# A change to a kernel

A Trainium2 kernel in raw Bass. Each change is traced through the code before it is run; then its result is given, and at the end why.

## The inputs

From the reference program:

~~~python
kernel_name = 'mk_adj_resnorm_d4_adj_r2_0f46ea'
~~~

The reference program's inputs, by name, type and shape:

~~~text
x: float32 [32, 256, 128]
adj: float32 [256, 256]
L0_gnn_bias_in: float32 [256, 128]
L0_gnn_bias_out: float32 [256, 128]
L0_gnn_gate_w_in: float32 [128, 1]
L0_gnn_gate_b_in: float32 [256, 1]
L0_gnn_gate_w_out: float32 [128, 1]
L0_gnn_gate_b_out: float32 [256, 1]
L0_gnn_loop_gate: float32 [128, 1]
L1_gnn_W1: float32 [256, 128]
L1_gnn_b1: float32 [256]
L1_gnn_g1: float32 [256]
L1_gnn_be1: float32 [256]
L1_gnn_W2: float32 [128, 256]
L1_gnn_b2: float32 [128]
L1_gnn_g2: float32 [128]
L1_gnn_be2: float32 [128]
L2_gnn_W: float32 [128, 128]
L2_gnn_a: float32 [256, 1]
L3_gnn_Wg0: float32 [128, 128]
L3_gnn_bg0: float32 [128]
L3_gnn_Wg1: float32 [128, 128]
L3_gnn_bg1: float32 [128]
L3_gnn_Wih: float32 [4, 512, 128]
L3_gnn_Whh: float32 [4, 512, 128]
L3_gnn_bih: float32 [4, 512]
L3_gnn_bhh: float32 [4, 512]
~~~

## The kernel

This version passes the check below. Parts that the changes do not touch are left out, as marked.

~~~python
from collections import namedtuple
from contextlib import ExitStack
import concourse.bass as bass
import numpy as np
from concourse import mybir
from concourse.alu_op_type import AluOpType as ALU
F32 = mybir.dt.float32
ACT = mybir.ActivationFunctionType
AX = mybir.AxisListType
P = 128
BATCH, NODES, FEAT = 32, 256, 128
NC = NODES // P
GB = 4
GROUPS = BATCH // GB
TILES = NC * GB
COLS = GB * NODES
HID = 256
HC = HID // P
BANK = 512
SKIPS = 4
NX = 4
EPS = 1e-5
SLOPE = 0.2
MASKED = -1e30
STEPS = [(1, 0, 0, NODES // 2), (1, 0, NODES // 2, NODES // 2)]
for _p in range(2, SKIPS + 1):
    STEPS += [(_p, _s, 0, NODES // _p) for _s in range(_p)]
NSTEP = len(STEPS)
I, F, G, O = range(4)
# ... lines 30 to 35 left out
NGATE = len(GATE_AT)
FORGETS = [sum(STEPS[j][1] > 0 for j in range(k)) for k in range(NSTEP + 1)]
LAST_BEFORE = {p: max(k for k in range(NSTEP) if STEPS[k][0] < p) for p in range(2, SKIPS + 1)}
EARLY = {}
_at = 0
for _name, _n in (("GW", 4), ("GBI", NC * GB * 4), ("BIO", 2 * NC * P)):
# ... lines 42 to 44 left out
LATER = {}
_at = 0
for _name, _n in (("bih", 16), ("bhh", 16), ("b1", 2), ("g1", 2), ("be1", 2), ("b2", 1), ("g2", 1), ("be2", 1),
                  ("AR", P + 1), ("WTR", P), ("W1T", HID), ("W2T", HC * P), ("WX", P + 1), ("WG", 2 * P), ("BG1", P), ("bg0", 1)):
# ... lines 49 to 51 left out
Front = namedtuple("Front", "PA PB AB X2 X2T MS E1 E2 WH Z Z2 kk1 kk2 MX ZM MM EB S4 RD")
def build(nc, x, xt, adj, early_in, later_in, lstm_w, out):
    ctx = ExitStack()
    with ctx:
        def sb(name, shape):
            return ctx.enter_context(nc.sbuf_tensor(name, [P] + shape, F32))
        def sem(name):
            return ctx.enter_context(nc.semaphore(name))
        def reach(eng, s, n):
            if isinstance(n, int) and n <= 0:
                return
            eng.wait_ge(s, n)
        X1 = sb("X1", [GROUPS, TILES * P])
        HB = sb("HB", [HC, GROUPS * COLS])
        O2T = HB[:, 0, :]
        late = HB[:, 1, :].rearrange("p (k n) -> p k n", k=4)
        MS, E1, E2 = (late[:, k, :].rearrange("p (t n) -> p t n", n=NODES) for k in range(3))
        HS = late[:, 3, 0:2 * BANK].rearrange("p (k n) -> p k n", k=2)
        ZF = late[:, 3, 2 * BANK:4 * BANK]
        AN = late[:, 0, 0:BANK].rearrange("p (c n) -> p c n", c=NC)
        DGS = late[:, 2, 0:P]
        four = sb("four", [NX, TILES * P])
        XIN = four
        Z2 = four[:, 0]
        OUT = four[:, 2:4]
        one_a = sb("one_a", [COLS])
        one_b = sb("one_b", [COLS])
        AG = S0T = one_b
        one_c = sb("one_c", [COLS])
        U = one_c
        one_d = sb("one_d", [COLS])
        H0T = one_d
        V = [one_d, one_a]
        Z = sb("Z", [TILES * P])
# ... lines 86 to 91 stand in the diff
        raw_f = raw[:]
        XT = raw[:].rearrange("p (k r) n -> p k (r n)", k=NX)
        TG = [raw_f[:, q, :] for q in range(4)]
        TC, CA, CF, CELL = (raw_f[:, 4 + q, :] for q in range(4))
        WT = sb("WT", [2, SKIPS * 4, P])
        ident = sb("ident", [P])
        AD = sb("AD", [2, NC, NODES])
        ADJ, ADJT = AD[:, 0], AD[:, 1]
        AHT = sb("AHT", [NC, NODES])
        SUMS = sb("SUMS", [NODES])
        ones = sb("ones", [P])
        NEG = sb("NEG", [NC, NODES])
        early = sb("early", [NEARLY])
        later = sb("later", [NLATER])
        def first(name):
            at, n = EARLY[name]
            return early[:, at:at + n]
        def rest(name):
            at, n = LATER[name]
            return later[:, at:at + n]
        GW = first("GW")
        GBI = first("GBI")
        BIO = first("BIO").rearrange("p (k c d) -> p k c d", k=2, c=NC)
        AR, WTR, W1T, WX = rest("AR"), rest("WTR"), rest("W1T"), rest("WX")
        W2T = rest("W2T").rearrange("p (c d) -> p c d", c=HC)
        WG = rest("WG").rearrange("p (k d) -> p k d", k=2)
        BG1 = rest("BG1")
        WA2 = sb("WA2", [P])
        BL = sb("BL", [SKIPS, 4])
        deg = sb("deg", [4, NC])
        dinv = sb("dinv", [NC])
        pw = sb("pw", [8])
        GZ = sb("GZ", [TILES, 4])
        GT = sb("GT", [TILES, 4])
        GG = [sb(f"GG{k}", [TILES, 4]) for k in range(2)]
        GS = [sb(f"GS{k}", [TILES]) for k in range(2)]
        ST1 = sb("ST1", [HC, GROUPS * 2, 6])
        ST2 = sb("ST2", [GROUPS * 2, 6])
        BN = sb("BN", [8, HC])
        BNM = sb("BNM", [HC, 2])
# ... lines 132 to 140 left out
        PA = ctx.enter_context(nc.psum_tensor("PA", [P, 2 * BANK], F32))
        PB = ctx.enter_context(nc.psum_tensor("PB", [P, 2 * BANK], F32))
        QQ = ctx.enter_context(nc.psum_tensor("QQ", [P, 4 * BANK], F32))
        Q = [QQ[:, k * BANK:(k + 1) * BANK] for k in range(4)]
        def banks(a, b):
            return [b[:, 0:BANK], b[:, BANK:], a[:, 0:BANK], a[:, BANK:]]
        def tiles(buf, n):
            return buf.rearrange("p (t n) -> p t n", n=n)
        QA, QB = QQ[:, 0:2 * BANK], QQ[:, 2 * BANK:]
        spare = raw[:].rearrange("p k n -> p (k n)")
        flat = four[:].rearrange("p k n -> p (k n)")
        fronts = [
            Front(PA, PB, banks(PA, PB), X2, one_a, MS, E1, E2, WH, Z, Z2, 0, 1, MX[0], ZM[0], MM[0], EB[0], S4[0], RD[0]),
            Front(QA, QB, banks(QA, QB), spare[:, 0:COLS], one_c, tiles(spare[:, COLS:3 * COLS], NODES),
                  tiles(late[:, 3, :], NODES), tiles(HT[:].rearrange("p k n -> p (k n)"), NODES),
                  tiles(flat[:, 2 * COLS:2 * COLS + TILES * (P + 2)], P + 2), four[:, 1], four[:, 1], 2, 2,
# ... lines 157 to 159 left out
        def before(g):
            return 0 if g == 1 else g
        (adj_in, early_ok, later_ok, lstm_in, sent0, sent1,
         ident0, ident_ok, exponent_ok, zero_ok, masks_ok) = (sem(n) for n in (
             "adj_in", "early_ok", "later_ok", "lstm_in", "sent0", "sent1", "ident0", "ident_ok", "exponent_ok", "zero_ok", "masks_ok"))
        x_in = [sem(f"x_in{k}") for k in range(NX)]
        xt_in = [sem(f"xt_in{k}") for k in range(NX)]
        sent = [sent0, sent1]
        setup_pe, setup_dve, setup_step, deg_ok, dinv_ok = (
# ... lines 169 to 176 stand in the diff
        bn_step, bn_var, bn_rstd, bn_ok = (sem(n) for n in ("bn_step", "bn_var", "bn_rstd", "bn_ok"))
        act_ok, out2_ps, out2_ok, out2_st = (sem(n) for n in ("act_ok", "out2_ps", "out2_ok", "out2_st"))
        (yt_ok, y_ps, z1_ok, x2t_ps, x2t_ok, s2_ps, wh_ps, wh_ok, max_ok, s4_ok, eb_a, eb_b, eb_ok, lin_ok, exps_ok,
         e_ok, et_ps, pt_ok, att_ps, rd_ok, z2_ok, sp_ps, sp_ok, y0_ps, y0_ok, h0_ok, y1_ps,
         y1_ok, h1_ps, h1_ok, ht_ps, zf_ok) = (sem(n) for n in (
             "yt_ok", "y_ps", "z1_ok", "x2t_ps", "x2t_ok", "s2_ps", "wh_ps", "wh_ok", "max_ok", "s4_ok", "eb_a",
             "eb_b", "eb_ok", "lin_ok", "exps_ok", "e_ok", "et_ps", "pt_ok", "att_ps", "rd_ok", "z2_ok", "sp_ps",
             "sp_ok", "y0_ps", "y0_ok", "h0_ok", "y1_ps", "y1_ok", "h1_ps", "h1_ok", "ht_ps",
             "zf_ok"))
        g_ps, g_ok, ca_ok, cf_ok, cell_ok, tc_ok, h_ok = (
            sem(n) for n in ("g_ps", "g_ok", "ca_ok", "cf_ok", "cell_ok", "tc_ok", "h_ok"))
        def tile(buf, c, b):
            t = c * GB + b
            return buf[:, t * P:(t + 1) * P]
        def tile_of(buf, g, c, b):
            at = (c * GB + b) * P
            return buf[:, g, at:at + P]
        def turned(buf, c, b):
            at = b * NODES + c * P
            return buf[:, at:at + P]
        ORDER = [(c, b) for c in range(NC) for b in range(GB)]
        def col(name, k=0, n=1):
            at = LATER[name][0] + k
            return later[:, at:at + n]
        def steps_view(buf, k):
            nw = STEPS[k][3]
            return buf[:, 0:nw * GB].rearrange("p (w b) -> p w b", b=GB)
# ... lines 204 to 207 left out
        def by_batch(buf):
            return buf.rearrange("p (n b) -> p b n", b=GB)
# ... lines 210 to 212 left out
        def upto(n):
            return min(n, GROUPS)
        def slots(slot):
            for s in range(2, GROUPS + 3):
                slot(s, s % 2, s < GROUPS, 1 <= s < GROUPS + 1, 2 <= s < GROUPS + 2, s >= 3)
        block = ctx.enter_context(nc.Block())
        @block.sync
        def _(sp):
            def load_xt(g):
                sp.dma_start(XT[:, g % NX], xt[g]).then_inc(xt_in[g % NX], 16)
            def load_x(g):
                sp.dma_start(XIN[:, g % NX], x[g]).then_inc(x_in[g % NX], 16)
            sp.dma_start(early[:], early_in).then_inc(early_ok, 16)
            load_xt(0)
# ... lines 227 to 234 stand in the diff
            for g in range(NX, GROUPS):
                sp.wait_ge(gate_ps, g - NX + 1)
                load_xt(g)
                sp.wait_ge(mix3, g - NX + 1)
                load_x(g)
            sp.dma_start(WT[:], lstm_w).then_inc(lstm_in, 16)
            def store(g, par):
                sp.wait_ge(ln[3]["out"], TILES * (g + 1))
                sp.dma_start(out[g], OUT[:, par]).then_inc(sent[par], 16)
            with sp.Fori(0, GROUPS // 2) as i:
                for par in range(2):
                    store(i * 2 + par, par)
            for par in range(2):
                sp.wait_ge(sent[par], 16 * GROUPS // 2)
        @block.gpsimd
        def _(pool):
            pool.memset(ident[:], 0.0).then_inc(ident0, 1)
            pool.wait_ge(ident0, 1)
            pool.affine_select(out=ident[:], in_=ident[:], compare_op=ALU.not_equal, fill=1.0, base=0,
# ... lines 254 to 296 stand in the diff
                pool.tensor_tensor(BN[:, 1 + 3 * k, 0:n], BN[:, 3 * k, 0:n], pw[:, 0:n], ALU.pow).then_inc(bn_rstd, 1)
            pool.wait_ge(yt_ok, 1)
            def scaled(g):
                if g >= GROUPS:
                    return
                o2 = O2T[:, g * COLS:(g + 1) * COLS]
                pool.tensor_scalar(o2, o2, BN[:, 4, 0:1], BN[:, 5, 0:1], ALU.mult, ALU.add).then_inc(yt_ok, 1)
            def tail(g, par):
                rstd(3, 2, g)
                pool.wait_ge(ln[3]["rstd"], g + 1)
                reach(pool, sent[par], (g - par) * 8)
                for t in range(TILES):
                    pool.tensor_scalar(OUT[:, par, t * P:(t + 1) * P], ZF[:, t * P:(t + 1) * P], MEAN[2][:, t:t + 1],
                                       RSD[2][:, t:t + 1], ALU.add, ALU.mult).then_inc(ln[3]["out"], 1)
            def weights(g):
                f = front(g)
                for b in range(GB):
                    pool.wait_ge(lin_ok, GB * g + b + 1)
                    reach(pool, et_ps, GB * before(g))
                    pool.tensor_tensor(f.E1[:, b:TILES:GB], f.E2[:, b:TILES:GB], f.MS[:, 2 * b:2 * b + 2], ALU.add).then_inc(e_ok, 1)
            def slot(s, par, A, B, L, T):
                if A:
                    rstd(1, 0, s)
                if T:
                    tail(s - 3, 1 - par)
                if A:
                    weights(s)
                    scaled(s + 2)
                    rstd(2, 1, s)
            scaled(1)
            rstd(1, 0, 0)
            rstd(1, 2, 1)
            scaled(2)
            scaled(3)
            weights(0)
            weights(1)
            rstd(2, 1, 0)
            rstd(2, 2, 1)
# ... lines 335 to 353 stand in the diff
                    pe.wait_ge(early_ok, 16)
                reach(pe, gate_z, g)
                for c, b in ORDER:
                    at = (c * GB + b) * 4
                    mm = pe.matmul(Q[3][:, at:at + 4], turned(XT[:, g % NX], c, b), GW, start=True, stop=True)
                mm.then_inc(gate_ps, 1)
            def neighbours(g):
                pe.wait_ge(x_in[g % NX], 16 * (g // NX + 1))
                reach(pe, mix1, TILES * g)
                for n in range(NC):
                    for m in range(NC):
                        mm = pe.matmul(PB[:, n * BANK:(n + 1) * BANK], ADJT[:, m, n * P:(n + 1) * P],
# ... lines 366 to 376 stand in the diff
                mm.then_inc(agg1_ps, 1)
            def widen(g):
                pe.wait_ge(agg1_ok, g + 1)
                for r in range(4):
# ... lines 381 to 393 stand in the diff
                    neighbours(g)
                spread(g - 1)
                if g + 2 < GROUPS:
                    gates(g + 2)
# ... lines 398 to 405 stand in the diff
                                       start=(h == 0), stop=(h == HC - 1))
                    mm.then_inc(out2_ps, 1)
            for g in range(GROUPS):
                output1(g)
            def a_residual(g):
                pe.wait_ge(yt_ok, g + 1)
                reach(pe, z2_ok, TILES * before(g))
                for c, b in ORDER:
                    at = g * COLS + b * NODES + c * P
                    mm = pe.transpose(tile(front(g).PA, c, b), O2T[:, at:at + P], ident[:])
                mm.then_inc(y_ps, 1)
            def a_turn(g):
                pe.wait_ge(ln[1]["out"], TILES * (g + 1))
                reach(pe, sp_ok, before(g))
                for c, b in ORDER:
                    mm = pe.transpose(turned(front(g).PA, c, b), tile(front(g).X2, c, b), ident[:])
                mm.then_inc(x2t_ps, 1)
            def a_scores(g):
                pe.wait_ge(x2t_ok, g + 1)
                reach(pe, y0_ok, before(g))
                f = front(g)
                for q in range(2):
                    mm = pe.matmul(f.PB[:, q * BANK:(q + 1) * BANK], WA2[:], f.X2T[:, q * BANK:(q + 1) * BANK],
                                   start=True, stop=True)
                mm.then_inc(s2_ps, 1)
            def a_project(g, c):
                if c:
                    pe.wait_ge(wh_ok, NC * g + c)
                for b in range(GB):
                    mm = pe.matmul(front(g).PA[:, b * NODES:b * NODES + P + 1], turned(front(g).X2T, c, b), WX, start=True, stop=True)
                mm.then_inc(wh_ps, 1)
            def a_turn_e(g):
                f = front(g)
                for b in range(GB):
                    pe.wait_ge(exps_ok, GB * g + b + 1)
                    if b == 0:
                        pe.wait_ge(max_ok, TILES * (g + 1))
                        reach(pe, y1_ok, before(g))
                    if b == 2:
                        pe.wait_ge(wh_ok, NC * (g + 1))
                        reach(pe, h1_ok, before(g))
                    for c in range(NC):
                        for m in range(NC):
                            at = m * NODES + c * P
                            mm = pe.transpose(f.AB[b][:, at:at + P], f.E1[:, c * GB + b, m * P:(m + 1) * P], ident[:])
                    mm.then_inc(et_ps, 1)
            def a_attend(g, batches):
                f = front(g)
                for b in batches:
                    pe.wait_ge(pt_ok, GB * g + b + 1)
                    for c in range(NC):
                        for m in range(NC):
                            mm = pe.matmul(f.AB[b][:, c * NODES:c * NODES + P + 2],
# ... lines 459 to 461 left out
            def a_spread0(g):
                pe.wait_ge(ln[2]["out"], TILES * (g + 1))
                pe.wait_ge(z1_ok, upto(g + 2))
                for b in range(GB):
                    for m in range(NC):
                        mm = pe.matmul(PA[:, b * NODES:(b + 1) * NODES], tile_of(X1, g, m, b), ADJT[:, m, :],
# ... lines 468 to 513 left out
            def t_turn(g, par):
                pe.wait_ge(h_ok, NSTEP * (g + 1))
                pe.wait_ge(z2_ok, upto(g + 3) * TILES)
                reach(pe, y1_ok, upto(g + 2)) if g + 3 >= GROUPS else None
                for c, b in ORDER:
                    mm = pe.transpose(tile(PB, c, b), by_batch(HT[:, par])[:, b, c * P:(c + 1) * P], ident[:])
# ... lines 520 to 568 left out
            a_turn_e(1)
            a_spread0(0)
            a_weigh0(0)
            a_attend(1, range(GB))
            a_weigh1(0)
            a_spread1(0)
            pe.wait_ge(lstm_in, 16)
            slots(slot)
        @block.scalar
# ... lines 578 to 584 stand in the diff
                act.wait_ge(gate_z, g + 1)
                act.activation(GT[:], GZ[:], ACT.Tanh, scale=0.5).then_inc(gate_t, 1)
            def loops(g):
                act.wait_ge(gate_g, g + 1)
                reach(act, both_ok, g)
                act.wait_ge(x_in[g % NX], 16 * (g // NX + 1))
                for c, b in ORDER:
# ... lines 592 to 597 stand in the diff
                act.activation(AG[:], PA[:], ACT.Copy).then_inc(agg1_ok, 1)
                for r in range(4):
# ... lines 600 to 622 stand in the diff
                act.activation(front(g).X2T[:], front(g).PA[:], ACT.Copy).then_inc(x2t_ok, 1)
            def a_projected(g, c):
                act.wait_ge(wh_ps, NC * g + c + 1)
                reach(act, att_ps, GB * before(g))
                reach(act, eb_ok, before(g))
                act.activation(front(g).WH[:, c * GB:(c + 1) * GB, 0:P + 1],
                               front(g).PA[:].rearrange("p (b n) -> p b n", b=GB)[:, :, 0:P + 1], ACT.Copy).then_inc(wh_ok, 1)
            def a_lin(g, batches):
                act.wait_ge(s4_ok, g + 1)
                act.wait_ge(max_ok, TILES * (g + 1))
                reach(act, e_ok, GB * before(g))
                f = front(g)
                for b in batches:
                    for c in range(NC):
                        t = c * GB + b
                        e = act.activation(f.E2[:, t], f.MS[:, 2 * b + c], ACT.Relu, bias=f.S4[:, t:t + 1], scale=4.0)
                    e.then_inc(lin_ok, 1)
            def a_exps(g, batches):
                act.wait_ge(eb_ok, g + 1)
                f = front(g)
                for b in batches:
                    act.wait_ge(e_ok, GB * g + b + 1)
                    for c in range(NC):
                        t = c * GB + b
                        e = act.activation(f.E1[:, t], f.E1[:, t], ACT.Exp, bias=f.EB[:, t:t + 1], scale=SLOPE)
                    e.then_inc(exps_ok, 1)
            def a_spread(g):
                act.wait_ge(sp_ps, g + 1)
                reach(act, y0_ps, g)
                act.activation(S0T[:], PA[:], ACT.Copy).then_inc(sp_ok, 1)
# ... lines 653 to 655 left out
            def lstm(g, k):
# ... lines 657 to 659 left out
                for q in gates_of(k):
                    act.wait_ge(g_ps, NGATE * g + GATE_AT[k, q] + 1)
                    reach(act, h_ok, j)
                    act.activation(TG[q][:, 0:n], Q[q][:, 0:n], ACT.Tanh, scale=0.5 if q == G else 0.25,
                                   bias=BL[:, p - 1, q:q + 1]).then_inc(g_ok, 1)
                act.wait_ge(cell_ok, j + 1)
                act.activation(TC[:, 0:n], CELL[:, 0:n], ACT.Tanh, scale=0.5).then_inc(tc_ok, 1)
            def slot(s, par, A, B, L, T):
# ... lines 668 to 670 left out
                norm_apply(2, front(s - 1).kk2, front(s - 1).Z2, X1[:, s - 1], s - 1) if B else None
# ... lines 672 to 692 left out
            norm_apply(1, 0, Z, X2, 0)
            a_turned(0)
            norm_apply(1, 2, front(1).Z, front(1).X2, 1)
# ... lines 696 to 704 left out
            norm_apply(2, 1, Z2, X1[:, 0], 0)
# ... lines 706 to 709 left out
        def _(dve):
            count = [0]
            def done(ins):
                count[0] += 1
                ins.then_inc(setup_step, 1)
                dve.wait_ge(setup_step, count[0])
            def gate_sum(g):
                dve.wait_ge(gate_ps, g + 1)
                if g == 0:
                    dve.wait_ge(early_ok, 16)
                reach(dve, gate_t, g)
                dve.tensor_tensor(GZ[:].rearrange("p t q -> p (t q)"), Q[3][:, 0:TILES * 4],
                                  GBI, ALU.add).then_inc(gate_z, 1)
# ... lines 723 to 728 stand in the diff
                dve.tensor_tensor(GS[g % 2][:], GG[g % 2][:, :, 0], GG[g % 2][:, :, 1], ALU.add).then_inc(gate_s, 1)
            dve.memset(WH[:], 1.0).then_inc(zero_ok, 1)
# ... lines 731 to 736 stand in the diff
                s = slice(c * P, (c + 1) * P)
                done(dve.tensor_tensor_reduce(DGS, ADJ[:, c, s], ident[:], 1.0, 0.0, ALU.mult, ALU.add, deg[:, 2, c:c + 1]))
            done(dve.tensor_reduce(deg[:, 0, :], ADJ, AX.X, ALU.add))
            done(dve.tensor_reduce(deg[:, 1, :], ADJT, AX.X, ALU.add))
            dve.tensor_tensor(deg[:, 0, :], deg[:, 0, :], deg[:, 1, :], ALU.add).then_inc(deg_ok, 1)
# ... lines 742 to 754 stand in the diff
                if c == 0:
                    done(diag)
# ... lines 757 to 773 stand in the diff
                dve.wait_ge(ln[k]["stats"], TILES * (g + 1))
                dve.tensor_tensor(SUM[kk][:], STL[kk][:, :, 1:3], STL[kk][:, :, 4:6], ALU.add).then_inc(ln[k]["sum"], 1)
                dve.tensor_tensor(DIF[kk][:], STL[kk][:, :, 1], STL[kk][:, :, 4], ALU.subtract).then_inc(ln[k]["dif"], 1)
                dve.wait_ge(ln[k]["dif"], g + 1)
                dve.tensor_tensor(SQD[kk][:], DIF[kk][:], DIF[kk][:], ALU.mult).then_inc(ln[k]["sqd"], 1)
                dve.wait_ge(ln[k]["sum"], g + 1)
                dve.tensor_scalar(MEAN[kk][:], SUM[kk][:, :, 0], -0.5, None, ALU.mult).then_inc(ln[k]["mean"], 1)
                dve.wait_ge(ln[k]["sqd"], g + 1)
                dve.scalar_tensor_tensor(out=SQD[kk][:], in0=SQD[kk][:], scalar=P / 4.0, in1=SUM[kk][:, :, 1],
                                         op0=ALU.mult, op1=ALU.add).then_inc(ln[k]["m2"], 1)
                dve.wait_ge(ln[k]["m2"], g + 1)
                dve.tensor_scalar(VAR[kk][:], SQD[kk][:], 1.0 / P, EPS, ALU.mult, ALU.add).then_inc(ln[k]["var"], 1)
            def norm_apply(k, kk, z, to, g):
                dve.wait_ge(ln[k]["rstd"], g + 1)
                for t in range(TILES):
# ... lines 789 to 822 stand in the diff
                step[0] += 1
                ins.then_inc(bn_step, 1)
                dve.wait_ge(bn_step, step[0])
            def batch_norm(k, stats, n, bias, gamma, beta):
                var, rs, sh = BN[:, 3 * k, 0:n], BN[:, 3 * k + 1, 0:n], BN[:, 3 * k + 2, 0:n]
# ... lines 828 to 835 stand in the diff
                then(dve.tensor_tensor(sh, sh, rs, ALU.mult))
                dve.tensor_tensor(sh, sh, beta, ALU.add).then_inc(bn_ok, 1)
            dve.wait_ge(hid_st, 4 * GROUPS)
            batch_norm(0, [ST1[:, h].rearrange("p a s -> p (a s)") for h in range(HC)], HC,
                       col("b1", 0, 2), col("g1", 0, 2), col("be1", 0, 2))
            for g in range(GROUPS):
                for q in range(2):
# ... lines 843 to 849 stand in the diff
            o2 = O2T[:, 0:COLS]
            dve.tensor_scalar(o2, o2, BN[:, 4, 0:1], BN[:, 5, 0:1], ALU.mult, ALU.add).then_inc(yt_ok, 1)
            def a_sum1(g):
                dve.wait_ge(y_ps, g + 1)
                f = front(g)
                dve.tensor_tensor(f.Z[:], f.PA[:], X1[:, g, :], ALU.add).then_inc(z1_ok, 1)
                dve.wait_ge(z1_ok, g + 1)
                norm_stats(1, f.kk1, f.Z, g)
            def a_max(g):
                dve.wait_ge(s2_ps, g + 1)
                reach(dve, att_ps, GB * before(g))
                f = front(g)
                for b in range(GB):
                    for c in range(NC):
                        t = c * GB + b
                        dve.tensor_tensor_reduce(f.MS[:, 2 * b + c], f.PB[:, b * NODES:(b + 1) * NODES], NEG[:, c], 1.0, -3e38,
                                                 ALU.add, ALU.max, f.MX[:, t:t + 1]).then_inc(max_ok, 1)
            def a_bias(g):
# ... lines 868 to 871 left out
                reach(dve, lin_ok, GB * before(g))
                dve.tensor_scalar(f.S4[:], s1, 4.0, None, ALU.mult).then_inc(s4_ok, 1)
                dve.tensor_tensor(f.ZM[:], f.MX[:], s1, ALU.add).then_inc(eb_a, 1)
                dve.wait_ge(eb_a, g + 1)
                dve.scalar_tensor_tensor(out=f.MM[:], in0=f.ZM[:], scalar=SLOPE, in1=f.ZM[:], op0=ALU.mult, op1=ALU.max).then_inc(eb_b, 1)
                dve.wait_ge(eb_b, g + 1)
                reach(dve, exps_ok, GB * before(g))
                dve.scalar_tensor_tensor(out=f.EB[:], in0=s1, scalar=SLOPE, in1=f.MM[:], op0=ALU.mult,
# ... lines 880 to 885 left out
            def a_sum2(g):
                f = front(g)
                for b in range(GB):
# ... lines 889 to 891 left out
                    for c in range(NC):
                        dve.scalar_tensor_tensor(out=tile(f.Z2, c, b), in0=f.AB[b][:, c * NODES:c * NODES + P],
                                                 scalar=f.RD[:, 2 * b + c:2 * b + c + 1], in1=tile(f.X2, c, b),
                                                 op0=ALU.mult, op1=ALU.add).then_inc(z2_ok, 1)
            def a_norm2(g):
                dve.wait_ge(z2_ok, TILES * (g + 1))
                norm_stats(2, front(g).kk2, front(g).Z2, g)
            def a_biased0(g):
                dve.wait_ge(y0_ps, g + 1)
                reach(dve, y1_ps, g)
                dve.scalar_tensor_tensor(out=H0T[:].rearrange("p (b n) -> p b n", b=GB),
                                         in0=SUMS[:].unsqueeze(1).broadcast_to([P, GB, NODES]), scalar=rest("bg0"),
                                         in1=PB[:].rearrange("p (b n) -> p b n", b=GB),
                                         op0=ALU.mult, op1=ALU.add).then_inc(y0_ok, 1)
            def a_biased1(g):
                dve.wait_ge(y1_ps, g + 1)
                reach(dve, h1_ps, g)
                dve.tensor_tensor(Y[:].rearrange("p (t d) -> p t d", d=P), PB[:].rearrange("p (t d) -> p t d", d=P),
                                  BG1.unsqueeze(1).broadcast_to([P, TILES, P]), ALU.add).then_inc(y1_ok, 1)
            def a_hidden(g, par):
                dve.wait_ge(h1_ps, g + 1)
                reach(dve, ht_ps, g - 1)
                dve.tensor_scalar(by_batch(HT[:, par]), PA[:].rearrange("p (b n) -> p b n", b=GB), 0.0, 2.0,
                                  ALU.max, ALU.mult).then_inc(h1_ok, 1)
            def lstm(g, par, k):
# ... lines 917 to 919 left out
                gate = NGATE * g
                dve.wait_ge(g_ok, gate + GATE_AT[k, G] + 1)
                target = CELL if s == 0 else CA
                reach(dve, tc_ok, j) if s == 0 else None
                dve.scalar_tensor_tensor(out=target[:, 0:n], in0=TG[I][:, 0:n], scalar=1.0, in1=TG[G][:, 0:n],
                                         op0=ALU.add, op1=ALU.mult).then_inc(cell_ok if s == 0 else ca_ok, 1)
                if s > 0:
                    f = FORGETS[NSTEP] * g + FORGETS[k] + 1
                    dve.wait_ge(g_ok, gate + GATE_AT[k, F] + 1)
                    dve.wait_ge(cell_ok, j)
                    dve.scalar_tensor_tensor(out=CF[:, 0:n], in0=TG[F][:, 0:n], scalar=1.0, in1=CELL[:, 0:n],
                                             op0=ALU.add, op1=ALU.mult).then_inc(cf_ok, 1)
                    dve.wait_ge(ca_ok, f)
                    dve.wait_ge(cf_ok, f)
                    dve.scalar_tensor_tensor(out=CELL[:, 0:n], in0=CF[:, 0:n], scalar=0.5, in1=CA[:, 0:n],
                                             op0=ALU.mult, op1=ALU.add).then_inc(cell_ok, 1)
                dve.wait_ge(g_ok, gate + GATE_AT[k, O] + 1)
# ... lines 937 to 941 left out
                dve.scalar_tensor_tensor(out=to, in0=steps_view(TG[O], k), scalar=1.0, in1=steps_view(TC, k),
                                         op0=ALU.add, op1=ALU.mult).then_inc(h_ok, 1)
            def t_sum(g):
                dve.wait_ge(ht_ps, g + 1)
                reach(dve, ln[3]["out"], TILES * g)
                dve.scalar_tensor_tensor(out=ZF[:], in0=PB[:], scalar=0.5, in1=X1[:, g, :], op0=ALU.mult,
                                         op1=ALU.add).then_inc(zf_ok, 1)
# ... lines 949 to 1036 left out
~~~

## The check

Each version is built for the chip and then run in the instruction-level simulator with its race detector on. The run must end, and the outputs must be finite and agree with the reference within bounds. A version can fail by a data race, a semaphore race, a deadlock, NaN or inf, wrong values, a read of memory that it has not written, or a refusal by the build. The simulator fills memory that was never written with NaN and refuses most reads of bytes that still belong to an earlier tile.

## Change 1, to the kernel above

~~~diff
--- before.py
+++ after.py
@@ -86,6 +86,7 @@
         X2 = sb("X2", [TILES * P])
         Y = sb("Y", [TILES * P])
         V2 = Y
+        ZS = [Z, X2]
         WH = sb("WH", [TILES, P + 2])
         HT = sb("HT", [2, COLS])
         raw = sb("raw", [8, BANK])
@@ -169,8 +170,8 @@
             sem(n) for n in ("setup_pe", "setup_dve", "setup_step", "deg_ok", "dinv_ok"))
         gate_ps, gate_z, gate_t, gate_g, gate_s = (
             sem(n) for n in ("gate_ps", "gate_z", "gate_t", "gate_g", "gate_s"))
-        agg0_ps, loop_ok, bias_a, bias_b, bias_ok, both_ok, mix1, mix3 = (
-            sem(n) for n in ("agg0_ps", "loop_ok", "bias_a", "bias_b", "bias_ok", "both_ok", "mix1", "mix3"))
+        agg0_ps, loop_ok, bias_a, bias_b, bias_ok, both_ok, mix1, mix2, mix3, norm_ok = (
+            sem(n) for n in ("agg0_ps", "loop_ok", "bias_a", "bias_b", "bias_ok", "both_ok", "mix1", "mix2", "mix3", "norm_ok"))
         ln = [{s: sem(f"ln{k}_{s}") for s in ("stats", "sum", "dif", "sqd", "mean", "m2", "var", "rstd", "off", "out")} for k in range(4)]
         agg1_ps, agg1_ok, hid_ps, hid_ok, hid_st = (
             sem(n) for n in ("agg1_ps", "agg1_ok", "hid_ps", "hid_ok", "hid_st"))
@@ -227,8 +228,8 @@
             sp.dma_start(AD[:], adj).then_inc(adj_in, 16)
             load_x(0)
             load_xt(1)
+            load_x(1)
             sp.dma_start(later[:], later_in).then_inc(later_ok, 16)
-            load_x(1)
             for g in range(2, NX):
                 load_xt(g)
                 load_x(g)
@@ -254,43 +255,58 @@
                                pattern=[[-1, P]], channel_multiplier=1).then_inc(ident_ok, 1)
             pool.memset(pw[:], -0.5).then_inc(exponent_ok, 1)
             pool.wait_ge(exponent_ok, 1)
-            pool.wait_ge(deg_ok, 2)
-            pool.tensor_tensor(dinv[:], deg[:, 3, :], pw[:, 0:NC], ALU.pow).then_inc(dinv_ok, 1)
             def rstd(k, kk, g):
                 pool.wait_ge(ln[k]["var"], g + 1)
                 pool.tensor_tensor(RSD[kk][:], VAR[kk][:], pw[:], ALU.pow).then_inc(ln[k]["rstd"], 1)
                 if k in (0, 2) or (k == 1 and g < 2):
                     pool.wait_ge(ln[k]["mean"], g + 1)
                     pool.wait_ge(ln[k]["rstd"], g + 1)
-                    reach(pool, ln[k]["out"], TILES * g)
+                    reach(pool, ln[k]["out"], TILES * (g - 1 if k == 0 else g))
                     pool.tensor_tensor(OFF[kk][:], MEAN[kk][:], RSD[kk][:], ALU.mult).then_inc(ln[k]["off"], 1)
+            def wide(k):
+                return BIO[:, k].unsqueeze(2).broadcast_to([P, NC, GB, P])
+            def gate(g, k):
+                return GG[g % 2][:, :, k:k + 1].rearrange("p (c b) q -> p c b q", c=NC).broadcast_to([P, NC, GB, P])
+            def by_tile(buf):
+                return buf.rearrange("p (c b d) -> p c b d", c=NC, b=GB)
+            def two_terms(g):
+                pool.wait_ge(gate_g, g + 1)
+                reach(pool, mix2, g)
+                pool.tensor_tensor(by_tile(V2[:]), wide(1), gate(g, 1), ALU.mult).then_inc(bias_a, 1)
+                pool.wait_ge(x_in[g % NX], 16)
+                pool.tensor_tensor(by_tile(U[:]), by_tile(XIN[:, g % NX]), gate(g, 2), ALU.mult).then_inc(bias_b, 1)
+            def sum_two(g):
+                pool.wait_ge(bias_a, g + 1)
+                pool.wait_ge(bias_b, g + 1)
+                pool.tensor_tensor(V2[:], V2[:], U[:], ALU.add).then_inc(both_ok, 1)
             def biases(g):
-                def wide(k):
-                    return BIO[:, k].unsqueeze(2).broadcast_to([P, NC, GB, P])
-                def gate(k):
-                    return GG[g % 2][:, :, k:k + 1].rearrange("p (c b) q -> p c b q", c=NC).broadcast_to([P, NC, GB, P])
                 pool.wait_ge(gate_g, g + 1)
-                reach(pool, mix1, TILES * (g - 1))
-                v = V[g % 2][:].rearrange("p (c b d) -> p c b d", c=NC, b=GB)
-                v2 = V2[:].rearrange("p (c b d) -> p c b d", c=NC, b=GB)
-                pool.tensor_tensor(v, wide(0), gate(0), ALU.mult).then_inc(bias_a, 1)
-                pool.tensor_tensor(v2, wide(1), gate(1), ALU.mult).then_inc(bias_b, 1)
+                pool.wait_ge(mix1, TILES * (g - 1))
+                pool.tensor_tensor(by_tile(V[g % 2][:]), wide(0), gate(g, 0), ALU.mult).then_inc(bias_a, 1)
+                pool.wait_ge(mix2, 2)
+                pool.tensor_tensor(by_tile(V2[:]), wide(1), gate(g, 1), ALU.mult).then_inc(bias_b, 1)
                 pool.wait_ge(bias_a, g + 1)
                 pool.wait_ge(bias_b, g + 1)
                 pool.tensor_tensor(V[g % 2][:], V[g % 2][:], V2[:], ALU.add).then_inc(bias_ok, 1)
             def with_loop(g):
-                pool.wait_ge(bias_ok, g + 1)
+                pool.wait_ge(bias_ok, g - 1)
                 pool.wait_ge(loop_ok, TILES * (g + 1))
                 pool.tensor_tensor(V[g % 2][:], V[g % 2][:], U[:], ALU.add).then_inc(both_ok, 1)
             pool.wait_ge(early_ok, 16)
-            biases(0)
-            with_loop(0)
-            for g in range(GROUPS):
-                if g + 1 < GROUPS:
-                    biases(g + 1)
-                rstd(0, 0, g)
+            two_terms(0)
+            pool.wait_ge(deg_ok, 2)
+            pool.tensor_tensor(dinv[:], deg[:, 3, :], pw[:, 0:NC], ALU.pow).then_inc(dinv_ok, 1)
+            sum_two(0)
+            two_terms(1)
+            rstd(0, 0, 0)
+            sum_two(1)
+            biases(2)
+            for g in range(1, GROUPS):
+                rstd(0, g % 2, g)
                 if g + 1 < GROUPS:
                     with_loop(g + 1)
+                if g + 2 < GROUPS:
+                    biases(g + 2)
             for k in range(2):
                 pool.wait_ge(bn_var, k + 1)
                 n = HC if k == 0 else 1
@@ -335,19 +351,19 @@
             slots(slot)
         @block.tensor
         def _(pe):
-            def setup():
+            def turn_adj():
                 pe.wait_ge(ident_ok, 1)
                 pe.wait_ge(zero_ok, 2)
                 for m in range(NC):
                     pe.matmul(Q[1][:, 0:NODES], ones[:], ADJT[:, m, :], start=(m == 0), stop=(m == NC - 1))
-                pe.wait_ge(later_ok, 16)
-                pe.matmul(Q[2][:, 0:P + 1], WTR, AR, start=True, stop=True).then_inc(setup_pe, 1)
                 pe.wait_ge(setup_dve, 1)
                 for c in range(NC):
                     for m in range(NC):
                         mm = pe.transpose(PA[:, m * NODES + c * P:m * NODES + (c + 1) * P], AN[:, c, m * P:(m + 1) * P], ident[:])
                 mm.then_inc(setup_pe, 1)
-            pe.wait_ge(adj_in, 16)
+            def vectors():
+                pe.wait_ge(later_ok, 16)
+                pe.matmul(Q[2][:, 0:P + 1], WTR, AR, start=True, stop=True).then_inc(setup_pe, 1)
             def gates(g):
                 pe.wait_ge(xt_in[g % NX], 16 * (g // NX + 1))
                 if g == 0:
@@ -366,11 +382,11 @@
                                        XIN[:, g % NX, m * BANK:(m + 1) * BANK], start=(m == 0), stop=(m == NC - 1))
                 mm.then_inc(agg0_ps, 1)
             def spread(g):
-                pe.wait_ge(ln[0]["out"], TILES * (g + 1))
                 if g == 0:
                     pe.wait_ge(setup_dve, 2)
                 reach(pe, agg1_ok, g)
                 for b in range(GB):
+                    pe.wait_ge(ln[0]["out"], TILES * g + NC * (b + 1))
                     for m in range(NC):
                         mm = pe.matmul(PA[:, b * NODES:(b + 1) * NODES], tile_of(X1, g, m, b), AHT[:, m, :],
                                        start=(m == 0), stop=(m == NC - 1))
@@ -381,13 +397,15 @@
                     q, h = divmod(r, HC)
                     n = 4 * g + r
                     reach(pe, hid_ok, n - 2)
+                    reach(pe, hid_st, n - 2) if n - 3 >= 4 * (GROUPS - 1) else None
                     pe.matmul(Q[n % 3][:], W1T[:, h * P:(h + 1) * P], AG[:, q * BANK:(q + 1) * BANK],
                               start=True, stop=True).then_inc(hid_ps, 1)
             gates(0)
             pe.wait_ge(adj_in, 16)
             neighbours(0)
             gates(1)
-            setup()
+            turn_adj()
+            vectors()
             gates(2)
             for g in range(1, GROUPS + 1):
                 if g < GROUPS:
@@ -398,8 +416,8 @@
                 widen(g - 1)
             pe.wait_ge(hid_ok, 4 * GROUPS)
             def output1(g):
-                pe.wait_ge(act_ok, 2 * (g + 1))
                 for q in range(2):
+                    pe.wait_ge(act_ok, HC * (2 * g + q + 1))
                     reach(pe, out2_ok, 2 * (g - 2) + q + 1)
                     for h in range(HC):
                         mm = pe.matmul(Q[2 * (g % 2) + q][:], W2T[:, h, :], HB[:, h, g * COLS + q * BANK:g * COLS + (q + 1) * BANK],
@@ -578,7 +596,7 @@
         def _(act):
             def norm_apply(k, kk, z, to, g):
                 act.wait_ge(ln[k]["off"], g + 1)
-                for t in range(TILES):
+                for t in [c * GB + b for b in range(GB) for c in range(NC)]:
                     act.activation(to[:, t * P:(t + 1) * P], z[:, t * P:(t + 1) * P], ACT.Identity, bias=OFF[kk][:, t:t + 1],
                                    scale=RSD[kk][:, t:t + 1]).then_inc(ln[k]["out"], 1)
             def squash(g):
@@ -592,6 +610,15 @@
                     t = c * GB + b
                     act.activation(tile(U, c, b), tile(XIN[:, g % NX], c, b), ACT.Copy,
                                    scale=GG[g % 2][:, t, 2:3]).then_inc(loop_ok, 1)
+            def first_bias(g):
+                act.wait_ge(gate_g, g + 1)
+                for c, b in ORDER:
+                    t = c * GB + b
+                    act.activation(tile(V[g % 2], c, b), BIO[:, 0, c, :], ACT.Copy, scale=GG[g % 2][:, t, 0:1]).then_inc(loop_ok, 1)
+            def scaled_adj():
+                act.wait_ge(dinv_ok, 1)
+                for c in range(NC):
+                    act.activation(AN[:, c, :], ADJ[:, c, :], ACT.Copy, scale=dinv[:, c:c + 1]).then_inc(norm_ok, 1)
             def hidden(g):
                 act.wait_ge(agg1_ps, g + 1)
                 reach(act, hid_ps, 4 * g)
@@ -600,23 +627,32 @@
                     q, h = divmod(r, HC)
                     n = 4 * g + r
                     act.wait_ge(hid_ps, n + 1)
+                    act.wait_ge(hid_st, n + 1) if g == GROUPS - 1 else None
                     act.activation(HB[:, h, g * COLS + q * BANK:g * COLS + (q + 1) * BANK], Q[n % 3][:], ACT.Copy).then_inc(hid_ok, 1)
             squash(0)
-            loops(0)
+            first_bias(0)
+            scaled_adj()
             squash(1)
-            for g in range(GROUPS + 1):
+            first_bias(1)
+            squash(2)
+            norm_apply(0, 0, ZS[0], X1[:, 0], 0)
+            for g in range(1, GROUPS + 1):
                 if g + 1 < GROUPS:
                     loops(g + 1)
-                if g >= 1:
-                    hidden(g - 1)
-                norm_apply(0, 0, Z, X1[:, g], g) if g < GROUPS else None
+                hidden(g - 1)
                 if g + 2 < GROUPS:
                     squash(g + 2)
+                norm_apply(0, g % 2, ZS[g % 2], X1[:, g], g) if g < GROUPS else None
             act.wait_ge(bn_ok, 1)
-            with act.Fori(0, GROUPS) as g:
+            act.wait_ge(hid_ok, 4 * GROUPS)
+            with act.Fori(0, GROUPS * 2) as i:
                 for h in range(HC):
-                    v = HB[:, h, bass.ds(g * COLS, COLS)]
+                    v = HB[:, h, bass.ds(i * BANK, BANK)]
                     act.activation(v, v, ACT.Relu, bias=BN[:, 2, h:h + 1], scale=BN[:, 1, h:h + 1]).then_inc(act_ok, 1)
+            for q in range(2):
+                act.wait_ge(out2_st, 2 * (GROUPS - 1) + q + 1)
+                at = (GROUPS - 1) * COLS + q * BANK
+                act.activation(O2T[:, at:at + BANK], Q[2 * ((GROUPS - 1) % 2) + q][:], ACT.Copy).then_inc(out2_ok, 1)
             def a_turned(g):
                 act.wait_ge(x2t_ps, g + 1)
                 reach(act, wh_ps, NC * before(g))
@@ -723,6 +759,7 @@
             def gate_out(g):
                 dve.wait_ge(gate_t, g + 1)
                 reach(dve, loop_ok, TILES * (g - 1))
+                reach(dve, bias_a, g - 1)
                 reach(dve, bias_b, g - 1)
                 dve.tensor_scalar(GG[g % 2][:], GT[:], 0.5, 0.5, ALU.mult, ALU.add).then_inc(gate_g, 1)
                 dve.wait_ge(gate_g, g + 1)
@@ -731,6 +768,7 @@
             dve.memset(ones[:], 1.0).then_inc(zero_ok, 1)
             dve.wait_ge(zero_ok, 2)
             gate_sum(0)
+            gate_out(0)
             dve.wait_ge(adj_in, 16)
             dve.wait_ge(ident_ok, 1)
             for c in range(NC):
@@ -742,13 +780,9 @@
             dve.wait_ge(deg_ok, 1)
             dve.scalar_tensor_tensor(out=deg[:, 3, :], in0=deg[:, 0, :], scalar=1.0, in1=deg[:, 2, :],
                                      op0=ALU.add, op1=ALU.subtract).then_inc(deg_ok, 1)
-            gate_out(0)
-            dve.tensor_scalar(NEG[:], ADJ, 0.0, MASKED, ALU.is_equal, ALU.mult).then_inc(masks_ok, 1)
-            gate_sum(1)
             dve.wait_ge(dinv_ok, 1)
             for c in range(NC):
-                done(dve.tensor_scalar(AN[:, c, :], ADJ[:, c, :], dinv[:, c:c + 1], None, ALU.mult))
-            for c in range(NC):
+                dve.wait_ge(norm_ok, c + 1)
                 s = slice(c * P, (c + 1) * P)
                 diag = dve.scalar_tensor_tensor(out=AN[:, c, s], in0=ident[:], scalar=dinv[:, c:c + 1], in1=AN[:, c, s],
                                                 op0=ALU.mult, op1=ALU.add)
@@ -757,17 +791,18 @@
                 else:
                     diag.then_inc(setup_dve, 1)
             def setup_late():
+                dve.wait_ge(setup_pe, 1)
+                done(dve.tensor_scalar(AHT[:, 0, :], PA[:, 0:NODES], dinv[:, 0:1], None, ALU.mult))
+                done(dve.tensor_scalar(AHT[:, 1, :], PA[:, NODES:2 * NODES], dinv[:, 1:2], None, ALU.mult))
                 dve.wait_ge(later_ok, 16)
                 done(dve.tensor_tensor(BL[:].rearrange("p k q -> p (k q)"), col("bih", 0, 16), col("bhh", 0, 16), ALU.add))
                 done(dve.tensor_scalar(BL[:, :, 0:2], BL[:, :, 0:2], 0.5, None, ALU.mult))
                 done(dve.tensor_scalar(BL[:, :, 3:4], BL[:, :, 3:4], 0.5, None, ALU.mult))
-                dve.wait_ge(setup_pe, 1)
+                dve.wait_ge(setup_pe, 2)
                 done(dve.tensor_copy(WX[:, P:P + 1], Q[2][:, 0:1]))
                 done(dve.tensor_copy(SUMS[:], Q[1][:, 0:NODES]))
-                done(dve.tensor_copy(WA2[:], Q[2][:, 1:P + 1]))
-                dve.wait_ge(setup_pe, 2)
-                done(dve.tensor_scalar(AHT[:, 0, :], PA[:, 0:NODES], dinv[:, 0:1], None, ALU.mult))
-                dve.tensor_scalar(AHT[:, 1, :], PA[:, NODES:2 * NODES], dinv[:, 1:2], None, ALU.mult).then_inc(setup_dve, 1)
+                dve.tensor_copy(WA2[:], Q[2][:, 1:P + 1]).then_inc(setup_dve, 1)
+                dve.tensor_scalar(NEG[:], ADJ, 0.0, MASKED, ALU.is_equal, ALU.mult).then_inc(masks_ok, 1)
             def norm_stats(k, kk, z, g):
                 for t in range(TILES):
                     dve.bn_stats(STL[kk][:, t, :], z[:, t * P:(t + 1) * P]).then_inc(ln[k]["stats"], 1)
@@ -789,34 +824,50 @@
                     dve.tensor_scalar(to[:, t * P:(t + 1) * P], z[:, t * P:(t + 1) * P], MEAN[kk][:, t:t + 1],
                                       RSD[kk][:, t:t + 1], ALU.add, ALU.mult).then_inc(ln[k]["out"], 1)
             def mix(g):
+                z = ZS[g % 2]
                 dve.wait_ge(gate_s, g + 1)
                 dve.wait_ge(agg0_ps, g + 1)
-                dve.wait_ge(both_ok, g + 1)
-                reach(dve, ln[0]["out"], TILES * g)
+                if g < 2:
+                    dve.wait_ge(loop_ok, TILES * (g + 1))
+                else:
+                    dve.wait_ge(both_ok, g + 1)
+                reach(dve, ln[0]["out"], TILES * (g - 1))
                 for t in range(TILES):
-                    dve.scalar_tensor_tensor(out=Z[:, t * P:(t + 1) * P], in0=PB[:, t * P:(t + 1) * P], scalar=GS[g % 2][:, t:t + 1],
+                    dve.scalar_tensor_tensor(out=z[:, t * P:(t + 1) * P], in0=PB[:, t * P:(t + 1) * P], scalar=GS[g % 2][:, t:t + 1],
                                              in1=V[g % 2][:, t * P:(t + 1) * P], op0=ALU.mult, op1=ALU.add).then_inc(mix1, 1)
                 dve.wait_ge(mix1, TILES * (g + 1))
-                dve.scalar_tensor_tensor(out=Z[:], in0=Z[:], scalar=0.0, in1=XIN[:, g % NX], op0=ALU.max,
+                if g == 0:
+                    gate_sum(1)
+                if g < 2:
+                    dve.wait_ge(both_ok, g + 1)
+                    dve.tensor_tensor(z[:], z[:], V2[:], ALU.add).then_inc(mix2, 1)
+                    dve.wait_ge(mix2, g + 1)
+                if g == 0:
+                    gate_out(1)
+                dve.scalar_tensor_tensor(out=z[:], in0=z[:], scalar=0.0, in1=XIN[:, g % NX], op0=ALU.max,
                                          op1=ALU.add).then_inc(mix3, 1)
                 dve.wait_ge(mix3, g + 1)
-                norm_stats(0, 0, Z, g)
+                norm_stats(0, g % 2, z, g)
             def hidden_stats(g):
                 for r in range(4):
                     q, h = divmod(r, HC)
-                    dve.wait_ge(hid_ok, 4 * g + r + 1)
-                    dve.bn_stats(ST1[:, h, g * 2 + q, :], HB[:, h, g * COLS + q * BANK:g * COLS + (q + 1) * BANK]).then_inc(hid_st, 1)
+                    n = 4 * g + r
+                    if g < GROUPS - 1:
+                        dve.wait_ge(hid_ok, n + 1)
+                        src = HB[:, h, g * COLS + q * BANK:g * COLS + (q + 1) * BANK]
+                    else:
+                        dve.wait_ge(hid_ps, n + 1)
+                        src = Q[n % 3][:]
+                    dve.bn_stats(ST1[:, h, g * 2 + q, :], src).then_inc(hid_st, 1)
             for g in range(GROUPS):
-                if g + 1 < GROUPS:
-                    gate_out(g + 1)
                 mix(g)
                 if g == 0:
                     setup_late()
-                if g >= 2:
-                    hidden_stats(g - 2)
                 if g + 2 < GROUPS:
                     gate_sum(g + 2)
-            hidden_stats(GROUPS - 2)
+                    gate_out(g + 2)
+                if g >= 1:
+                    hidden_stats(g - 1)
             hidden_stats(GROUPS - 1)
             step = [0]
             def then(ins):
@@ -828,8 +879,8 @@
                 mean = BN[:, 6, 0:n]
                 for h in range(n):
                     then(dve.bn_aggr(BNM[:, h, :], stats[h]))
+                dve.tensor_scalar(var, BNM[:, 0:n, 1], EPS, None, ALU.add).then_inc(bn_var, 1)
                 then(dve.tensor_tensor(mean, BNM[:, 0:n, 0], bias, ALU.add))
-                dve.tensor_scalar(var, BNM[:, 0:n, 1], EPS, None, ALU.add).then_inc(bn_var, 1)
                 then(dve.tensor_tensor(sh, bias, mean, ALU.subtract))
                 dve.wait_ge(bn_rstd, k + 1)
                 then(dve.tensor_tensor(rs, rs, gamma, ALU.mult))
@@ -843,7 +894,8 @@
                     src = Q[2 * (g % 2) + q]
                     dve.wait_ge(out2_ps, 2 * g + 1 + q)
                     dve.bn_stats(ST2[:, g * 2 + q, :], src[:]).then_inc(out2_st, 1)
-                    dve.tensor_copy(O2T[:, g * COLS + q * BANK:g * COLS + (q + 1) * BANK], src[:]).then_inc(out2_ok, 1)
+                    if g < GROUPS - 1:
+                        dve.tensor_copy(O2T[:, g * COLS + q * BANK:g * COLS + (q + 1) * BANK], src[:]).then_inc(out2_ok, 1)
             dve.wait_ge(out2_st, 2 * GROUPS)
             batch_norm(1, [ST2[:].rearrange("p a s -> p (a s)")], 1, col("b2"), col("g2"), col("be2"))
             dve.wait_ge(bn_ok, 2)
~~~

### Trace

1. Hunks in diff order.
- `ZS = [Z, X2]`: a second name for two existing tiles.
- Semaphores `mix2` and `norm_ok` added.
- SP: `load_x(1)` moves ahead of `later`.
- Pool: `dinv` moved; `rstd` OFF guard at `g - 1` for k=0; new `two_terms`, `sum_two`; `biases` and `with_loop` run from g=2.
- PE: `setup` split into `turn_adj` and `vectors`; one `adj_in` wait dropped; `spread` waits per batch; `widen` gains a `hid_st` wait; `output1` waits per half.
- ACT: b-major `norm_apply`; new `first_bias`, `scaled_adj`; reordered main loop; relu over 16 half groups; last O2T copies.
- DVE: `gate_out` guard on `bias_a`; `gate_out(0)` early; AN scaling removed; `setup_late` reordered; `mix` rewritten; `hidden_stats(7)` reads PSUM; `bn_var` moved; last `tensor_copy` skipped.

2. Start-up: is there a cycle? DVE runs `gate_sum(0)`, then `gate_out(0)`, which needs `gate_t` 1 from `squash(0)`, which needs only `gate_z` 1. Pool `two_terms(0)` needs `gate_g` 1 and `x_in[0]` 16. `dinv` needs `deg_ok` 2, which DVE gives without waiting on Pool. ACT `first_bias(0)` gives `loop_ok` 8, then `scaled_adj` waits `dinv_ok`. DVE waits `norm_ok` 1, 2, then raises `setup_dve` to 1. `mix(0)` needs `gate_s` 1, `agg0_ps` 1, `loop_ok` 8, then `gate_sum(1)` needs `gate_ps` 2. PE issues `gates(1)` before `turn_adj`, so that closes. `both_ok` 1 comes from `sum_two(0)`, which precedes every Pool wait on `gate_g` 2.

3. After that, `gate_out(1)` needs `gate_t` 2 from `squash(1)`, which follows only `scaled_adj`. `two_terms(1)` then gets `gate_g` 2 and `mix2` 1. `rstd(0, 0, 0)` needs the end of `mix(0)`, which waits for no later Pool work. ACT puts `squash(2)` before `norm_apply` of group 0: it needs `gate_z` 3, DVE `gate_sum(2)` after `setup_late`. PE reaches `gates(2)` after `vectors`, needing `later_ok` and `gate_z` 2. None of these needs `norm_apply(0)`. No cycle.

4. Do U and V2 get overwritten too soon? `two_terms(1)` first waits `mix2` 1; `mix2` 1 follows `both_ok` 1, so `sum_two(0)` has read both and `mix(0)` has read V2. `biases(2)` waits `mix1` 8 for V[0] and `mix2` 2 for V2. `loops(2)` waits `both_ok` 2, so `sum_two(1)` is done with U. `biases(3)` comes after `with_loop(2)`, which waited `bias_ok` 1, so the previous add has read V2. V[1] needs `mix1` 16, the wait written. These orders hold by waits.

5. Counts. `bias_a` and `bias_b` rise once a group in both forms, so `pool.wait_ge(bias_a, g + 1)` fits. `bias_ok` starts at g=2, hence `g - 1`. `loop_ok` is 8 a group on ACT alone. `both_ok` is one a group on Pool alone. `gate_out(2)` waits `loop_ok` 8, `bias_a` 1, `bias_b` 1 before rewriting GG[0]; its three readers are `first_bias(0)` and the two products of `two_terms(0)`.

6. GT and GZ. `squash(2)` rewrites GT after `gate_z` 3; `gate_sum(2)` follows `gate_out(1)`'s own wait on `gate_g` 2. GZ is guarded by `reach(dve, gate_t, g)`.

7. Steady trip g=3. DVE: `mix(3)` needs `both_ok` 4 from `with_loop(3)`, issued on Pool after `rstd(0, 0, 2)`. Then `gate_sum(5)` needs PE `gates(5)`, behind `neighbours(3)` and `spread(2)`. `gate_out(5)` needs `squash(5)`, behind `loops(4)` and `hidden(2)`. `loops(4)` needs `gate_g` 5 (DVE trip 2) and `both_ok` 4; `hidden(2)` needs `widen(2)`, fed by `norm_apply` of group 2. `hidden_stats(2)` follows. All lead backwards. The last trip g=7 has no gates, and `norm_apply` of group 7 feeds `spread(7)` and `widen(7)`.

8. ZS and statistics. `mix(g)` waits `out` at 8(g-1), so the normalisation of group g-2, which read this Z and its RSD and OFF, is complete. VAR and MEAN of that parity are then free, and Pool's OFF guard uses the same count. X2 has no printed use before phase two, where ACT writes it after the chain through `bn_ok` and `y_ps`.

9. `x_in`: the ACT wait for groups 0 and 1 is gone. XIN's readers there are Pool (waits 16), PE (waits) and DVE, which has `agg0_ps` and `both_ok`. `load_x(4)` waits `mix3` 1, after all three. Closed.

10. Set-up. `adj_in` is still waited before `neighbours(0)`, and `gates(0)` reads no adjacency. `setup_pe` 1 is now the transposes and 2 the vectors; `setup_late` waits in that order and reads PA, then Q[1] and Q[2]. `spread(0)` waits `setup_dve` 2, after both AHT writes. `scaled_adj` reads ADJ behind `dinv_ok`, which follows DVE's `adj_in` wait. AN lies in HB[:, 1, 0:512], rewritten only in `hidden(0)`, far later. Per-batch `spread`: 8g + 2(b+1) matches the b-major order c=0, 1.

11. Last group's PSUM. n = 28..31 use Q[1], Q[2], Q[0], Q[1]. `hidden(7)` waits `hid_st` n+1, so ACT and DVE never read one bank together. n=31 waits `hid_ok` 29 and `hid_st` 29. Closed. As DVE no longer proves the HB writes, `act.wait_ge(hid_ok, 4 * GROUPS)` does before the in-place relu. Half i = 2g+q gives `act_ok` 2(2g+q+1), the PE wait.

12. `out2_ok` now rises on two engines: 14 on DVE, 2 on ACT. Can PE's largest wait, 2·5+1+1 = 12, be met by an ACT increment? ACT's first needs `out2_st` 15, a bn_stats issued after copy 14. The Trainium skill's VectorE page says a next op does not start until the pipe empties, and its PSUM page calls VectorE's queue strict FIFO, so 14 arrive first. Banks Q[2] and Q[3] are read by ACT after DVE's statistics on them, and the half it overwrites in O2T was read before `out2_ps` 15 or 16.

13. Who orders those copies before the reader? Pool's `scaled(7)` runs in slot 5 after `weights(5)`, whose `lin_ok` waits are met by ACT instructions issued well after the copies on a strict FIFO queue. `a_scores(1)` rewrites Q[2:4] after `x2t_ok` 2, also later ACT work. The passing DVE `o2` line likewise rests on a later DVE count, `out2_st` 16, for its own copies, so this kind of order is already in use.

14. Batch norm: `var` reads BNM after the aggregate's wait, and `mean` is BN row 6, disjoint from Pool's rows. NEG moves after `setup_dve` 2, with its only printed use in `a_max`. New operands are legal: the Pool products are all SBUF, and bn_stats on PSUM is used already.

15. No fault is found. The riskiest access is ACT's last O2T copy, with `out2_ok` shared by two engines; it is closed by `act.wait_ge(out2_st, 2 * (GROUPS - 1) + q + 1)` and by `weights` before `scaled(7)`. The forecast is a pass, with the remaining doubt on a semaphore or data race there.

Verdict before the run: it passes the check (chance of passing: 82 in 100).

### Result

The version passed the check. It also gave the right result on a Trainium2 chip.

## Why change 1 passed

A near version failed with a data race:

~~~text
RaceCondition: Single-core race (core 0)
READ(HB) without proper synchronization with prior op WRITE(HB) which is Activation instruction #176, but this READ is only synchronized with Activation instructions through #175.
Prior Instruction I-3005 : ACT Activation wait:S[hid_st]>=30 out=[dt.float32@HB_set+15360:[[16384, 128], [1, 512]]] in=[dt.float32@QQ_set+1024:[[2048, 128], [1, 512]], 0, 1, 0] func=ActivationFunctionType.Copy  update:S[hid_ok]++1
[cut]
~~~

From that version to this one:

~~~diff
--- before.py
+++ after.py
@@ -645,4 +645,5 @@
                 norm_apply(0, g % 2, ZS[g % 2], X1[:, g], g) if g < GROUPS else None
             act.wait_ge(bn_ok, 1)
+            act.wait_ge(hid_ok, 4 * GROUPS)
             with act.Fori(0, GROUPS * 2) as i:
                 for h in range(HC):
~~~

The easiest place to break was the in-place relu over HB. Earlier, `hidden_stats` waited `hid_ok` for every group, so DVE's `bn_ok` carried proof back to ACT that all HB copies had landed. Now, for the last group, DVE waits `hid_ps` and reads `Q[n % 3]`, so `bn_ok` no longer proves those writes.

What remained in the near version came through PE: for n = 31, `reach(pe, hid_ok, n - 2)` waits 29, which covers n = 0..28. That matches the message. I-3005 waits `hid_st` 30, so n = 29. Its source QQ+1024 is Q[2], and its target 15360 = 8192 + 7·1024, which is h = 1, q = 0 of group 7. It is Activation #176, while the read is synchronized only through #175, the copy for n = 28. The message does not print the reader; likely it is the relu.

The added `act.wait_ge(hid_ok, 4 * GROUPS)` waits for all 32 copies on the same engine before the loop. The rule comes from the message: the detector does not accept ACT's issue order as ordering a write before a later read, so a semaphore wait or an explicit drain must. Whether the near version would go wrong on a chip is not run.

The trace in hindsight. Step 11 decided it: it saw that DVE no longer proves the HB writes and named the `hid_ok` wait. Step 2 is false in "which DVE gives without waiting on Pool": DVE waits `ident_ok`, which Pool's `affine_select` raises, though Pool issues that earlier. Step 5 is false in "its three readers": GG[0] has a fourth, DVE's own GS add. Step 12 cites the pipe drain without the Trainium skill's warning that it is not a data-visibility fence. Step 13 rested on left-out ACT slot lines and on FIFO issue order. The result settles its doubt over the last O2T copies and the shared `out2_ok`, for the detector; the one chip run gave the right result.

To carry over. When a consumer's read moves from SBUF to the PSUM source, find every later access that relied on that consumer's old wait to prove the SBUF write, including in-place work on the writing engine itself, and check that another wait covers the last writes.
